# A change to a kernel

A Trainium2 kernel in raw Bass. Each change is traced through the code before it is run; then its result is given, and at the end why.

## The inputs

From the reference program:

~~~python
kernel_name = 'mk_macaron_d1_jaxref_r8_3e8491'
~~~

The reference program's inputs, by name, type and shape:

~~~text
L0_attn_x: float32 [8, 256, 256]
L0_attn_wq_idx: float32 [256, 2048]
L0_attn_wk_idx: float32 [256, 128]
L0_attn_w_iw: float32 [256, 16]
L0_attn_wq: float32 [256, 2048]
L0_attn_wk: float32 [256, 128]
L0_attn_wv: float32 [256, 128]
L0_attn_wo: float32 [2048, 256]
L0_ffn_gate_w: float32 [256, 8]
L0_ffn_w_gate: float32 [8, 256, 176]
L0_ffn_w_up: float32 [8, 256, 176]
L0_ffn_w_down: float32 [8, 176, 256]
L0_ffn_sw_gate: float32 [256, 352]
L0_ffn_sw_up: float32 [256, 352]
L0_ffn_sw_down: float32 [352, 256]
~~~

## The kernel

This version passes the check below. Parts that the changes do not touch are left out, as marked.

~~~python
import numpy as np
import concourse.bass as bass
import concourse.mybir as mybir
from collections import Counter
from contextlib import ExitStack
T = 2048
D = 256
NG = 4
GT = 512
NH = 16
NE = 8
HE = 176
NT = 39
BLOCK = 2432
PLACES = ([4608 + BLOCK * e for e in range(8)], [0, 2432, 4864, 8192, 10624, 13056, 16384, 18816])
ROOM = 2176
SPARE = NE * ROOM
BATCHES = (((0, 1), (2, 3)), ((0, 1), (2,), (3,)))
NEG = -1e30
MARK = -3e38
SCALE = float(128) ** -0.5
EPS = 1e-5
TILES = [(b, h, 384 * b + 128 * h, 128 * (h + 1)) for b in range(2) for h in range(2)]
def order():
    pend = []
    def bring(*names):
        return [("bring", q) for q in names]
    def split(eh, el, *names):
        return [("split", q, eh, el) for q in names]
    def norm(key, g, at, eng):
        return [(p, key, 4 * g, 4, at) for p in ("stats", "rough", "moments")] + [("centre", key, g, at, eng)]
    def part(n, q):
        return ("ex", n, q // 2, q % 2)
    def collect(n, *tiles):
        pend.extend(tiles)
        return [("collect", n, i) for i in tiles]
    def add(n, k):
        out = [("add", n, i) for i in pend[:k]]
        del pend[:k]
        return out
    def scatters(n, *groups):
        return [("scatter", n, i) for g in groups for i in range(4 * g, 4 * g + 4)]
    def shared(n, groups, fills):
# ... lines 44 to 69 left out
            yield from fills(j)
    def prefetch(n):
        return [("fetch", n, j) for j in range(4)]
    yield from [("load", "x0"), ("load", "ident"), ("load", "gw"), ("load", "iw"), ("load", "upper"), ("load", "row0")]
    yield from bring(("sh", 0, 0)) + [("load", "x1")] + bring(("sh", 0, 1))
    yield from [("load", "x2"), ("load", "x3"), ("blank", 0)]
    yield from norm("m0", 0, 0, "dve")
    yield from split("act", "dve", ("sh", 0, 0)) + [("gates",)]
    yield ("flip", "m0", 0, 6, 7)
    yield ("logits", 0, 0, 6)
    yield from split("act", "dve", ("sh", 0, 1)) + bring(("sh", 0, 2))
    yield from [(p, "m0", 4, 12, 4) for p in ("stats", "rough", "moments")] + [("centre", "m0", 1, 4, "act")]
    yield ("flip", "m0", 1, 4, 5)
    yield ("logits", 0, 1, 7)
    def fill1(s, late):
        if not late:
            if 1 <= s < 9:
                yield from split("act", "dve", part(0, 2 * s - 2), part(0, 2 * s - 1))
            if s < 8:
                yield from bring(part(0, 2 * s), part(0, 2 * s + 1))
        if (s, late) == (0, 0):
            yield from split("act", "dve", ("sh", 0, 2)) + [("centre", "m0", 2, 8, "act"), ("pick", 0, 0), ("sel", 0, 0)]
        elif (s, late) == (0, 1):
            yield ("centre", "m0", 3, 12, "act")
        elif (s, late) == (1, 0):
            yield from [("count", 0, 0, 6), ("place", 0, 0, 6)] + scatters(0, 0, 1)
        elif (s, late) == (1, 1):
            yield ("flip", "m0", 2, 6, 7)
        elif (s, late) == (2, 0):
            yield ("logits", 0, 2, 6)
        elif (s, late) == (2, 1):
            yield ("flip", "m0", 3, 6, 7)
        elif (s, late) == (3, 0):
            yield from [("logits", 0, 3, 6), ("pick", 0, 1), ("sel", 0, 1)]
        elif (s, late) == (4, 0):
            yield from [("count", 0, 1, 7), ("place", 0, 1, 7)] + scatters(0, 2, 3) + [("tables", 0)]
        elif (s, late) == (5, 0):
            yield from [("offs", 0, 6), ("zfill", 0)]
        elif (s, late) == (6, 0):
            yield ("slots", 0)
        elif (s, late) == (9, 1):
            yield from prefetch(0)
    yield from shared(0, [0, 2, 3], fill1)
    def fill2(j):
        if j == 3:
            yield ("choose", 0)
        names = [("sm", 0), ("sm", 1)] + [("wqi", k) for k in range(2, 8)]
        if j >= 6 and j % 4 == 2:
            i = (j - 6) // 4
            if i and i <= len(names):
                yield from split("pool", "pool", names[i - 1])
            if i < len(names):
                yield from bring(names[i])
    yield from sparse(0, fill2)
    def fill3(s, late):
        if not late:
            if s == 0:
                yield from collect(0, 0, 1, 2, 3)
            rest = [("wqi", 0), ("wqi", 1), ("sm", 2)]
            if s < 3:
                yield from bring(rest[s])
            if 1 <= s < 4:
                yield from split("act", "dve", rest[s - 1])
        elif s >= 2:
            yield from add(0, 1 if s < 4 else 2)
# ... lines 135 to 138 left out
    def weigh(name):
        return bring(name) + split("pool", "pool", name)
    def early(h):
        if h == 0:
            yield from collect(0, 4)
# ... lines 144 to 169 left out
    def begin_topk(g):
        left.extend((what, g, b, r) for b in range(2) for what, r in [("best", r) for r in range(4)] + [("mask", 0)])
        return [("causal", g, 0), ("causal", g, 1)]
    def drip(k):
        out = left[:k]
        del left[:k]
        return out
    nextq = [0]
    def ahead_to(U):
        while nextq[0] <= min(U, 63):
            yield ("q", nextq[0])
            nextq[0] += 1
# ... lines 182 to 202 left out
        at = lambda g: [(p, "m1", 4 * g, 4, 4 * g) for p in ("stats", "rough", "moments")]
# ... lines 204 to 209 left out
        elif U in (44, 45, 46):
# ... lines 211 to 306 left out
    def fill4(s, late):
# ... lines 308 to 311 left out
                yield from bring(part(1, 2 * s + 6), part(1, 2 * s + 7))
        if (s, late) == (0, 0):
            yield from norm("m1", 3, 12, "dve")
        elif (s, late) == (1, 0):
            yield ("flip", "m1", 3, 6, 7)
        elif (s, late) == (2, 0):
            yield from [("logits", 1, 3, 6), ("pick", 1, 2), ("sel", 1, 2)]
# ... lines 319 to 327 left out
    yield from sparse(1, lambda j: [("choose", 1)] if j == 3 else [])
    def fill5(s, late):
        if late:
            yield from collect(1, *range(4 * s, min(4 * s + 4, 16)))
            if s:
                yield from add(1, 4)
    yield from shared(1, [3], fill5)
    yield from add(1, 16)
def buffer(key, g):
    return {"m0": (0, 1, 2, 3), "a": (1, 1, 1, 1), "q": (4, 4, 4, 4), "m1": (1, 0, 1, 0)}[key][g]
def slot(key, g):
    return {"m0": (0, 1, 2, 3), "a": (0, 1, 1, 1), "q": (0, 0, 0, 1), "m1": (4, 5, 0, 1)}[key][g]
def turned(which, g):
    return "q" if which and g in (1, 2) else "a"
def task(st):
    n, g, i = st[1:4]
    return 3 * ((0, 3, 1, 2), (0, 1, 2, 3))[n][g] + i
# ... lines 345 to 373 left out
    n, at, whole = Counter(), {}, {}
    left = {}
    for st in stages:
        at[st] = dict(n)
# ... lines 378 to 403 left out
    def __init__(self, e):
        self.e, self.had = e, {}
    def wait_ge(self, sem, value):
        if value > self.had.get(sem.name, 0):
            self.e.wait_ge(sem, value)
            self.had[sem.name] = value
def macaron_kernel(nc, x, cst_in, row_in, gw_in, wsh_in, wex_in, wqi_in, ws_in, wiw_in, wq_in, wo_in, out):
# ... lines 411 to 415 left out
    ALU = mybir.AluOpType
    ACT = mybir.ActivationFunctionType
    AX = mybir.AxisListType
    stages = list(order())
    at, whole = tally(stages)
    ctx = ExitStack()
    with ctx:
        def sb(name, shape, dt=f32, stack=ctx):
            return stack.enter_context(nc.sbuf_tensor(name, shape, dt))
        def dram(name, shape, dt=f32):
            return nc.dram_tensor(name, shape, dt, kind="Internal").ap()
        def carve(arena, o, shape):
            v = arena[:, o:o + int(np.prod(shape))]
            if len(shape) == 2:
                v = v.rearrange("p (a b) -> p a b", b=shape[1])
            elif len(shape) == 3:
                v = v.rearrange("p (a b c) -> p a b c", b=shape[1], c=shape[2])
            return v
        def f(ap):
            return ap.bitcast(f32)
        X = sb("X", [128, 16, D])
        with ExitStack() as fs:
            XN23 = sb("XN23", [128, 2, 4, D], f32, fs)
        RT = sb("RT", [128, 7168], f32r)
        RR = sb("RR", [128, 24064], f32r)
        R1 = RR[:, 0:21504]
        stage = sb("stage", [128, 2, 768])
# ... lines 443 to 445 left out
        ident = sb("ident", [128, 128])
        onesb = sb("onesb", [128, 128], bf16)
        upperb = sb("upperb", [128, 128], bf16)
        SEL = sb("SEL", [128, 16, NE], bf16)
        TOT = sb("TOT", [128, 4, NE], bf16)
        XI = sb("XI", [128, 2, 16], u32)
        YI = sb("YI", [128, 2, 16], u32)
        OFF = sb("OFF", [1, NT], i32)
        ROWS = sb("ROWS", [1, NT], i32)
        CNTR = sb("CNTR", [1, NE], i32)
# ... lines 456 to 458 left out
        PA = sb("PA", [128, 2816])
        st6 = sb("st", [128, 16, 6])
        mv = sb("mv", [128, 16, 2])
        nt = sb("nt", [128, 16, 4])
        PS = [ctx.enter_context(nc.psum_tensor(f"ps{i}", [128, 512], f32)) for i in range(8)]
        XG = [dram(f"xg{n}", [SPARE + 128, D]) for n in range(2)]
        YD = [dram(f"yd{n}", [128 * NT, D]) for n in range(2)]
        XN = carve(PA, 0, (4, D))
# ... lines 467 to 480 left out
        class Work:
            def __init__(self, FA, RA):
                F = lambda o, *shape: carve(FA, o, shape)
                self.XS = [F(256 * k, D) for k in range(5)]
                self.YS = F(1280, 4, D)
                self.SM, self.TM = F(2304, 2, GT), F(3328, 2, GT)
                self.S, self.G = F(2304, 2, 176), F(2656, 2, 176)
                self.GA = F(0, 4, 2, D)
                self.GH, self.GL = carve(RA, 0, (3, GT)), carve(RA, 1536, (3, GT))
                self.XTH, self.XTL = carve(RA, 0, (3, D)), carve(RA, 768, (3, D))
                self.GTH, self.GTL = carve(RA, 1536, (2, D)), carve(RA, 2048, (2, D))
        with ExitStack() as fs:
            M0 = Work(sb("FA1", [128, 4352], f32, fs), sb("RA1", [128, 3072], f32r, fs))
        with ExitStack() as fs:
            A = lambda name, shape, dt=f32: sb(name, shape, dt, fs)
            SP = A("SP", [128, 2, 2, 384])
            W = [PA[:, 2048:2816], A("W", [128, 768])]
            PTH = R1[:, 16384:17152].rearrange("p (h n) -> p h n", h=2)
            PTL = R1[:, 17152:17920].rearrange("p (h n) -> p h n", h=2)
            OH, OL = R1[:, 17920:18432], R1[:, 18432:18944]
            QIH = R1[:, 18944:19200].rearrange("p (b n) -> p b n", b=2)
            QIL = R1[:, 19200:19456].rearrange("p (b n) -> p b n", b=2)
            QH = R1[:, 19456:20480].rearrange("p (r b n) -> p r b n", r=4, b=2)
            QL = R1[:, 20480:21504].rearrange("p (r b n) -> p r b n", r=4, b=2)
            QF = A("QF", [128, 4, 2, 128])
            KF = A("KF", [128, 2, 128])
            KH, KL = A("KH", [128, GT], f32r), A("KL", [128, GT], f32r)
            VH, VL = A("VH", [128, 4, 128], f32r), A("VL", [128, 4, 128], f32r)
            M8 = A("M8", [128, 4, 8])
            NB, SM, RC = (A(q, [128, 2, 4]) for q in ("NB", "SM", "RC"))
            KIH, KIL = A("KIH", [128, GT], f32r), A("KIL", [128, GT], f32r)
            R = A("R", [128, 2, 384])
            IW = A("IW", [128, 4, NH])
            I, IM = PA[:, 0:768], PA[:, 768:1536]
            KIF, QIF = carve(PA, 1536, (2, 128)), carve(PA, 1792, (2, 128))
        with ExitStack() as fs:
            M1 = Work(sb("FA", [128, 4352], f32, fs), sb("RA", [128, 3072], f32r, fs))
        MOE = [M0, M1]
        NORMED = [XN, xn, XN23[:, 0], XN23[:, 1], carve(stage[:].rearrange("p a b -> p (a b)"), 0, (4, D))]
        SLOTS = [(xh[:, k], xl[:, k]) for k in range(2)]
        SLOTS += [(carve(a_, o, (2, GT)), carve(a_, o + 1024, (2, GT)))
                  for a_, o in ((RT, 2048), (RT, 4096), (RT, 4608), (RR, 21504))]
        names = ["x0", "x1", "x2", "x3", "ident", "upper", "gw", "iwl", "row", "full0", "full1", "hi_act", "hi_pool",
                 "lo_dve", "lo_pool", "ones", "upperb", "blank", "rstd", "xn_dve", "xn_act", "xn_pool", "xt", "xh",
                 "ghi", "gates", "gate", "selected", "cnt", "xi", "cntr", "offc", "offp", "off", "yi", "shifted", "expd", "raised",
                 "weights", *(f"sct{g}" for g in range(4)), "zf",
# ... lines 527 to 532 left out
        S = {q: ctx.enter_context(nc.semaphore(f"s_{q}")) for q in names}
        block = ctx.enter_context(nc.Block())
        def weight(name):
            what, k = name[0], name[-1]
            if what == "sm":
                return ws_in[:, 256 * k:256 * k + 256], 256, (RR[:, 23552:24064] if k == 2 else
                                                              RT[:, 6144 + 512 * k:6656 + 512 * k])
            if what == "sh":
                return wsh_in[k], 768, (RR, RT)[name[1]][:, 1536 * k:1536 * k + 1536]
            if what == "ex":
                _, n, e, p = name
                w, o = (704, 0) if p == 0 else (512, 704)
                a = PLACES[n][e] + 2 * o
                return wex_in[e][:, o:o + w], w, RR[:, a:a + 2 * w]
            if what == "wqi":
                return wqi_in[k], 512, (RR[:, 21504 + 1024 * k:22528 + 1024 * k] if k < 2 else
                                        RT[:, 1024 * k - 2048:1024 * k - 1024])
            src, arena = {"wq": (wq_in, R1), "wo": (wo_in, R1[:, 8192:16384])}[what]
            return src[k], 512, arena[:, 1024 * k:1024 * k + 1024]
        stored = {st[1]: (st[3], at[st].get(("lo", st[3]), 0) + 1) for st in stages if st[0] == "split"}
        landed = {st[1]: at[st].get("bring", 0) for st in stages if st[0] == "bring"}
        by_place = {k: q for q, k in landed.items()}
        def lo_of(name):
            eng, value = stored[name]
            return S["lo_" + eng], value
        def fetches(n, j):
            k = j % 5
            return n * len(range(k, NT, 5)) + j // 5 + 1
        def stores(n, j):
            k = j % 4
            return n * len(range(k, NT, 4)) + j // 4 + 1
        def collects(n, i):
            return 4 * n + i // 4 + 1
        GU = [st for st in stages if st[0] == "gu"]
        FLIP = {st[1:3]: st for st in stages if st[0] == "flip"}
        LOGITS = {st[1:3]: st for st in stages if st[0] == "logits"}
        LAST = [[st for st in stages if st[0] == "count" and st[1] == m][-1] for m in range(2)]
        OFFS = [st for st in stages if st[0] == "offs"]
        PLACED = {(st[1], g): at[st].get("place", 0) + 1 for st in stages if st[0] == "place" for g in BATCHES[st[1]][st[2]]}
        CENTRED = {st[1:3]: (S["xn_" + st[4]], at[st].get(("xn", st[4]), 0) + 1) for st in stages if st[0] == "centre"}
        def drained(st, bank):
            return S[f"bank{bank}"], at[st].get(("bank", bank), 0) + 1
        def tm_done(c):
            if c < 0:
                return S["bank2"], 0
            return drained(GU[c], 2 + c % 2)
        def x_split(key, g):
            return [drained(FLIP[key, g], b) for b in FLIP[key, g][3:5]]
        def x_unread(key, g):
            if key == "m0":
                return S["gu"], 0
            if key == "a":
                return (S["gu"], (6, 24)[g]) if g < 2 else (S["qip"], 16 * g)
            if key == "q":
                return S["qp"], 16 * g
            return ((S["qip"], 64), (S["qip"], 64), (S["qp"], 48), (S["qp"], 64))[g]
        @block.tensor
        def _(e):
            t = Lane(e)
            regs = {}
            def three(o, pairs, first=True, last=True):
                seq = [q for lh, ll, rh, rl in pairs for q in ((lh, rh), (lh, rl), (ll, rh))]
                for i, (a, c) in enumerate(seq):
                    ins = e.matmul(o, a, c, start=first and i == 0, stop=last and i == len(seq) - 1,
                                   skip_group_check=True)
                return ins
            def plain(o, a, c, start=True, stop=True):
                return e.matmul(o, a, c, start=start, stop=stop, skip_group_check=True)
            def split_x(w, o, h, key, g):
                H, L = SLOTS[slot(key, g)]
                return [(w[:, o + 128 * dc:o + 128 * dc + 128], w[:, h + o + 128 * dc:h + o + 128 * dc + 128],
                         H[:, dc, :], L[:, dc, :]) for dc in range(2)]
            def narrow(bank, key, g, w, k):
                H, L = SLOTS[slot(key, g)]
                for i in range(4):
                    o, tok = 2 * k * i, slice(128 * i, 128 * i + 128)
                    for dc in range(2):
                        plain(PS[bank][:, o:o + 2 * k], H[:, dc, tok], w[:, dc, :], dc == 0, False)
                        ins = plain(PS[bank][:, o:o + k], L[:, dc, tok], w[:, dc, 0:k], False, dc == 1)
                return ins
            def products(bank, b, F, H, L, KXF, KXH, KXL):
                o, kb = PS[bank], slice(256 * b, 256 * b + 256)
                plain(o[:, 0:128], F[:, b, :], KXF[:, b, :])
                return three(o[:, 128:384], [(H[:, b, :], L[:, b, :], KXH[:, kb], KXL[:, kb])])
            for st in stages:
                kind, a, n = st[0], st[1:], at[st]
                def free(bank):
                    t.wait_ge(S[f"bank{bank}"], n.get(("bank", bank), 0))
                    if bank >= 4:
                        t.wait_ge(S["xres"], n.get("emptied", 0))
# ... lines 623 to 672 left out
                elif kind == "down":
# ... lines 674 to 676 left out
                    GH, GL = MOE[m].GH, MOE[m].GL
# ... lines 678 to 696 left out
                elif kind == "hidden":
# ... lines 698 to 707 left out
                    for dc in range(2):
                        H, L = (v[:, j % 3, 128 * dc:128 * dc + 128] for v in (MOE[m].XTH, MOE[m].XTL))
# ... lines 710 to 722 left out
                elif kind == "sink":
# ... lines 724 to 728 left out
                    for z in range(2):
                        H, L = (v[0:88, j % 2, 128 * z:128 * z + 128] for v in (MOE[m].GTH, MOE[m].GTL))
# ... lines 731 to 734 left out
                elif kind == "project":
# ... lines 736 to 741 left out
                    H, L = SLOTS[slot(key, g)]
# ... lines 743 to 780 left out
                elif kind == "l":
# ... lines 782 to 787 left out
                    F, H, L = (QF[:, h % 4], QH[:, h % 4], QL[:, h % 4]) if g < 2 else (QIF, QIH, QIL)
# ... lines 789 to 791 left out
                elif kind == "scores":
                    U = a[0]
# ... lines 794 to 803 left out
                elif kind == "flip_p":
                    U = a[0]
# ... lines 806 to 813 left out
                elif kind == "pv":
                    U = a[0]
# ... lines 816 to 826 left out
                elif kind == "wo":
                    U = a[0]
# ... lines 829 to 848 left out
        def _(e):
            t = Lane(e)
            def copy(o, i):
                return e.activation(o, i, ACT.Copy)
            for st in stages:
                kind, a, n = st[0], st[1:], at[st]
                if kind == "flip":
                    key, g = a[0:2]
                    t.wait_ge(*x_unread(key, g))
                    for dc, bank in enumerate(a[2:4]):
                        t.wait_ge(S["xt"], 2 * n.get("flip", 0) + 1 + dc)
                        copy(SLOTS[slot(key, g)][0][:, dc, :], PS[bank][:, :]).then_inc(S["xh"], 1)
                elif kind == "gates":
                    t.wait_ge(S["gw"], 16)
                    copy(gws[:, :, 0:NE], gw).then_inc(S["ghi"], 1)
                    t.wait_ge(S["iwl"], 16)
                    copy(wiws[:, :, 0:NH], wiw).then_inc(S["ghi"], 1)
                elif kind == "centre" and a[3] == "act":
                    key, g, o, _ = a
                    t.wait_ge(S["rstd"], n["moments"])
                    t.wait_ge(S["xt"], n.get(("flipped", buffer(key, g)), 0))
                    if key == "a":
                        t.wait_ge(S["sct1"], 128)
                    elif key == "q":
                        t.wait_ge(S["lo_pool"], n[("lo", "pool")])
                    elif (key, g) == ("m1", 1):
                        t.wait_ge(S["bias"], 16)
# ... lines 876 to 882 left out
                elif kind == "split" and a[1] == "act":
                    name = a[0]
                    _, w, dst = weight(name)
                    p = landed[name]
                    t.wait_ge(S[f"full{p % 2}"], 16 * (p // 2 + 1))
                    if name[0] in ("wqi", "sm"):
                        t.wait_ge(S["sink"], NT)
                    elif name[0] == "ex" and name[1] == 1:
                        t.wait_ge(S["y"], 64)
                    copy(dst[:, 0:w], stage[:, p % 2, 0:w]).then_inc(S["hi_act"], 1)
                elif kind == "choose":
                    t.wait_ge(S["shifted"], a[0] + 1)
                    e.activation(EX, EX, ACT.Exp).then_inc(S["expd"], 1)
                    e.activation(m2, m2, ACT.Exp).then_inc(S["raised"], 1)
                elif kind == "gu":
# ... lines 898 to 901 left out
                    t.wait_ge(S["sink"], n.get("sink", 0))
                    e.activation(MOE[m].SM[:, s % 2, :], PS[s % 2][:, :], ACT.Silu).then_inc(S[f"bank{s % 2}"], 1)
                elif kind == "gh":
                    m, g, i = a
                    s, c = task(st), n.get("gh", 0)
                    t.wait_ge(*tm_done(c))
                    t.wait_ge(S["down"], c - 2)
                    copy(MOE[m].GH[:, s % 3, :], MOE[m].TM[:, s % 2, :]).then_inc(S["gh"], 1)
                elif kind == "turn_x":
                    m, j = a
# ... lines 912 to 914 left out
                    if j == 0:
                        t.wait_ge(S["down"], n["down"])
                    copy(MOE[m].XTH[:, j % 3, :], PS[j % 2][:, 0:256]).then_inc(S["xth"], 1)
                elif kind == "hidden":
                    m, j = a
# ... lines 920 to 922 left out
                    if j == 0:
                        t.wait_ge(*tm_done(n["gu"] - 1))
                    e.activation(MOE[m].S[:, j % 2, :], PS[2 + j % 2][:, 0:176], ACT.Silu).then_inc(S["sil"], 1)
                elif kind == "turn_g":
                    m, j = a
                    c = NT * m + j
                    t.wait_ge(S["tg"], c + 1)
                    t.wait_ge(S["sink"], c - 1)
                    copy(MOE[m].GTH[0:88, j % 2, :], PS[4 + j % 2][0:88, 0:256]).then_inc(S["gth"], 1)
                elif kind == "sink" and a[1] % 2 == 0:
                    m, j = a
                    t.wait_ge(S["sink"], NT * m + j + 1)
                    t.wait_ge(S[f"yst{j % 4}"], 16 * (stores(m, j) - 1))
                    copy(MOE[m].YS[:, j % 4, :], PS[6][:, 0:256]).then_inc(S["bank6"], 1)
                elif kind == "attention":
                    t.wait_ge(S["down"], n["down"])
# ... lines 939 to 943 left out
                elif kind == "project":
                    which, g = a
                    c = n.get("project", 0)
                    XF, XH = ((KIF, KIH), (KF, KH))[which]
# ... lines 948 to 961 left out
                elif kind in ("qi", "q"):
                    if kind == "qi":
# ... lines 964 to 966 left out
                        if g < 2:
                            F, H = QF[:, h % 4], QH[:, h % 4]
                            t.wait_ge(S["lgp"], 2 * (c - 3))
                        else:
                            F, H = QIF, QIH
                            t.wait_ge(S["lgp"], 2 * c)
                    else:
                        c = a[0]
                        h = c % 16
                        F, H = QF[:, h % 4], QH[:, h % 4]
# ... lines 977 to 990 left out
                elif kind == "scores":
                    U = a[0]
# ... lines 993 to 1001 left out
                elif kind == "flip_p":
                    U = a[0]
# ... lines 1004 to 1007 left out
                elif kind == "pv":
                    U = a[0]
# ... lines 1010 to 1013 left out
        def _(e):
# ... lines 1015 to 1017 left out
            def then(ins):
                own[0] += 1
                ins.then_inc(S["dve"], 1)
                return own[0]
            def after(value):
                t.wait_ge(S["dve"], value)
            def tt(o, p, q, alu):
                return e.tensor_tensor(o, p, q, alu)
            def ts(o, i, p, q, o1, o2=ALU.bypass):
                return e.tensor_scalar(o, i, p, q, o1, o2) if q is not None else e.tensor_scalar(o, i, p, None, o1)
            for st in stages:
                kind, a, n = st[0], st[1:], at[st]
                def x_ready(key, g):
                    if key == "m0":
                        t.wait_ge(S[f"x{g}"], 16)
                    else:
                        t.wait_ge(S["xres"], whole[0 if key == "a" else "a", g])
# ... lines 1035 to 1077 left out
                elif kind == "centre" and a[3] == "dve":
                    key, g, o, _ = a
                    t.wait_ge(S["rstd"], n["moments"])
                    t.wait_ge(S["xt"], n.get(("flipped", buffer(key, g)), 0))
                    if key == "a":
# ... lines 1083 to 1089 left out
                elif kind == "split" and a[2] == "dve":
                    name = a[0]
                    _, w, dst = weight(name)
                    p = landed[name]
                    t.wait_ge(S["hi_" + a[1]], n.get(("hi", a[1]), 0) + 1)
                    tt(dst[:, w:2 * w], stage[:, p % 2, 0:w], f(dst[:, 0:w]),
                       ALU.subtract).then_inc(S["lo_dve"], 1)
                elif kind == "flip":
                    key, g = a[0:2]
                    H, L = SLOTS[slot(key, g)]
                    for dc, bank in enumerate(a[2:4]):
                        t.wait_ge(S["xh"], 2 * n.get("flip", 0) + 1 + dc)
                        tt(L[:, dc, :], PS[bank][:, :], f(H[:, dc, :]), ALU.subtract).then_inc(S[f"bank{bank}"], 1)
                elif kind == "logits":
                    m, g, bank = a
                    t.wait_ge(S["gate"], n.get("logits", 0) + 1)
                    if m:
                        t.wait_ge(S["lgp"], 128)
                        t.wait_ge(S["bias"], 16)
                        t.wait_ge(S["weights"], 1)
                    two = PS[bank][:, 0:64].rearrange("p (t k e) -> p t k e", k=2, e=NE)
                    t.wait_ge(S["dve"], own[0])
                    c = then(e.tensor_copy(LG[:, 4 * g:4 * g + 4, :], two[:, :, 0, :]))
                    after(c)
                    tt(LG[:, 4 * g:4 * g + 4, :], LG[:, 4 * g:4 * g + 4, :], two[:, :, 1, :], ALU.add).then_inc(
                        S[f"bank{bank}"], 1)
                elif kind in ("pick", "sel"):
# ... lines 1117 to 1122 left out
                    for g in groups:
                        b = LOGITS[m, g]
                        t.wait_ge(*drained(b, b[3]))
                    t.wait_ge(S["row"], 16 * (m + 1))
                    after(own[0])
                    for src, top, one in ((LG, m1, O1),) if kind == "pick" else ((MS, m2, O2),):
# ... lines 1129 to 1325 left out
                elif kind == "project":
                    which, g = a
                    c = n.get("project", 0)
                    XH, XL = ((KIH, KIL), (KH, KL))[which]
# ... lines 1330 to 1351 left out
                elif kind in ("qi", "q"):
                    if kind == "qi":
                        g, h = a
                        H, L = (QH[:, h % 4], QL[:, h % 4]) if g < 2 else (QIH, QIL)
                        t.wait_ge(S["qih"], 16 * g + h + 1)
                    else:
                        H, L = QH[:, a[0] % 4], QL[:, a[0] % 4]
# ... lines 1359 to 1405 left out
                elif kind == "scores":
                    U = a[0]
# ... lines 1408 to 1421 left out
                elif kind == "scale":
                    U = a[0]
# ... lines 1424 to 1427 left out
                elif kind == "flip_p":
                    U = a[0]
# ... lines 1430 to 1433 left out
                elif kind == "pv":
                    U = a[0]
                    t.wait_ge(S["oh"], U + 1)
                    tt(OL, PS[5][:, :], f(OH), ALU.subtract).then_inc(S["bank5"], 1)
                elif kind == "wo" and a[0] % 16 >= 14:
                    U = a[0]
# ... lines 1440 to 1446 left out
        def _(e):
            t = Lane(e)
            own = [0]
            def then(ins):
                own[0] += 1
                ins.then_inc(S["pool"], 1)
                t.wait_ge(S["pool"], own[0])
            def gather(dst, src, idx):
                return e.indirect_dma_start(out=dst, out_offset=None, in_=src,
                                            in_offset=bass.IndirectOffsetOnAxis(ap=idx, axis=0))
            for st in stages:
                kind, a, n = st[0], st[1:], at[st]
                if kind == "blank":
                    m = a[0]
                    if m == 0:
                        e.memset(onesb[:], 1.0).then_inc(S["ones"], 1)
                    else:
                        t.wait_ge(S["y"], 64)
                    e.memset(MOE[m].XS[4], 0.0).then_inc(S["blank"], 1)
                elif kind == "centre" and a[3] == "pool":
                    key, g, o, _ = a
                    t.wait_ge(S["rstd"], n["moments"])
                    t.wait_ge(S["xt"], n.get(("flipped", buffer(key, g)), 0))
                    for i in range(4):
# ... lines 1471 to 1473 left out
                elif kind == "split":
                    name, eh, el = a
                    _, w, dst = weight(name)
                    p = landed[name]
                    if eh == "pool":
                        t.wait_ge(S[f"full{p % 2}"], 16 * (p // 2 + 1))
                        if name[0] in ("sm", "wqi"):
                            t.wait_ge(S["gu"], 18)
                            for g in range(4):
                                t.wait_ge(S[f"sct{g}"], 128)
                        elif name[0] == "sh":
                            t.wait_ge(S["lgp"], 128)
                        elif name[0] == "ex":
                            t.wait_ge(S["qp"], 64)
                        e.tensor_copy(dst[:, 0:w], stage[:, p % 2, 0:w]).then_inc(S["hi_pool"], 1)
                    if el == "pool":
                        t.wait_ge(S["hi_" + eh], n.get(("hi", eh), 0) + 1)
                        e.tensor_tensor(dst[:, w:2 * w], stage[:, p % 2, 0:w], f(dst[:, 0:w]),
                                        ALU.subtract).then_inc(S["lo_pool"], 1)
                elif kind == "scatter":
                    m, i = a
# ... lines 1495 to 1501 left out
                elif kind == "collect":
                    m, i = a
                    k = i % 4
                    for b in range(4):
                        t.wait_ge(S[f"yst{b}"], 16 * (m + 1) * len(range(b, NT, 4)))
                    t.wait_ge(S["yi"], m + 1)
                    t.wait_ge(S["sink"], NT * (m + 1))
                    if i >= 4:
                        t.wait_ge(S["xres"], at["add", m, i - 4]["xres"] + 2)
                    for r in range(2):
                        gather(MOE[m].GA[:, k, r, :], YD[m], YI[:, r, i:i + 1]).then_inc(S[f"ga{k}{r}"], 16)
                elif kind == "attention":
                    t.wait_ge(S["down"], n["down"])
# ... lines 1515 to 1525 left out
                elif kind == "scale":
                    U = a[0]
# ... lines 1528 to 1536 left out
        def _(e):
# ... lines 1538 to 1547 left out
            for st in stages:
                kind, a, n = st[0], st[1:], at[st]
                if kind == "load":
                    dst, src, sem = loads[a[0]]
                    if a[0] == "row1":
                        t.wait_ge(S["lgp"], 128)
                        t.wait_ge(*drained(("scores", 47), 1))
                        t.wait_ge(*drained(("scores", 47), 2))
                    e.dma_start(dst, src).then_inc(S[sem], 16)
                elif kind == "bring":
                    src, w, _ = weight(a[0])
                    p = n.get("bring", 0)
                    if p >= 2:
                        t.wait_ge(*lo_of(by_place[p - 2]))
                    if a[0] == ("sh", 1, 0):
                        t.wait_ge(S["xt"], 2 * at[FLIP["q", 2]]["flip"] + 2)
                    e.dma_start(stage[:, p % 2, 0:w], src).then_inc(S[f"full{p % 2}"], 16)
                elif kind == "zfill":
                    m = a[0]
                    t.wait_ge(S["blank"], m + 1)
                    c = LAST[m]
                    t.wait_ge(*drained(c, c[3]))
                    for x_ in range(NE):
                        row = e.value_load(CNTR[0:1, x_:x_ + 1], min_val=0, max_val=SPARE - 128)
                        e.dma_start(XG[m][bass.ds(row, 128), :], MOE[m].XS[4]).then_inc(S["zf"], 16)
                    e.dma_start(XG[m][SPARE:SPARE + 128, :], MOE[m].XS[4]).then_inc(S["zf"], 16)
                elif kind == "fetch":
                    m, j = a
                    for g in range(4):
                        t.wait_ge(S[f"sct{g}"], 128 * (m + 1))
                    t.wait_ge(S["zf"], 144 * (m + 1))
                    t.wait_ge(*drained(OFFS[m], OFFS[m][2]))
                    if j >= 5:
                        t.wait_ge(S["tx"], NT * m + j - 4)
                    row = e.value_load(ROWS[0:1, j:j + 1], min_val=0, max_val=SPARE)
                    e.dma_start(MOE[m].XS[j % 5], XG[m][bass.ds(row, 128), :]).then_inc(S[f"xs{j % 5}"], 16)
                elif kind == "sink":
                    m, j = a
                    t.wait_ge(*drained(st, 6 + j % 2))
                    e.dma_start(YD[m][128 * j:128 * j + 128, :], MOE[m].YS[:, j % 4, :]).then_inc(S[f"yst{j % 4}"], 16)
                if kind in ("down", "add") and st[1] == 1:
                    g = st[2] if kind == "down" else st[2] // 4
# ... lines 1590 to 1595 left out
def kernel(**inputs):
# ... lines 1597 to 1601 left out
    def halves(w):
        return w.reshape(2, 128, w.shape[1]).transpose(1, 0, 2)
    def shared(w):
        w = _np.concatenate([w, _np.zeros((D, 32), w.dtype)], axis=1)
        return halves(w).reshape(128, 2, 3, 128).transpose(2, 0, 1, 3).reshape(3, 128, 256)
    down = _np.concatenate([a["ffn_sw_down"], _np.zeros((32, D), a["ffn_sw_down"].dtype)], axis=0).reshape(3, 128, D)
    wsh = _np.concatenate([shared(a["ffn_sw_gate"]), shared(a["ffn_sw_up"]), down], axis=2)
    def by_pairs(w):
        return halves(w).reshape(128, 2, 8, 2, 128).transpose(2, 0, 3, 1, 4).reshape(8, 128, 512)
# ... lines 1611 to 1616 left out
    row = _np.concatenate([less.reshape(64), ROOM * _np.arange(NE), NE - _np.arange(NE), _np.diff(PLACES[0]), [0],
                           _np.diff(PLACES[1]), [0], _np.zeros(24)])
    row = _np.broadcast_to(row, (128, 120)).copy()
# ... lines 1620 to 1636 left out
    for name in arrays:
        arrays[name] = _np.ascontiguousarray(arrays[name])
        args.append(nc.dram_tensor(name, arrays[name].shape, _mybir.dt.from_np(arrays[name].dtype),
                                   kind="ExternalInput").ap())
    args.append(nc.dram_tensor("out_0", (T, D), _mybir.dt.float32, kind="ExternalOutput").ap())
# ... lines 1642 to 1645 left out
~~~

## The check

Each version is built for the chip and then run in the instruction-level simulator with its race detector on. The run must end, and the outputs must be finite and agree with the reference within bounds. A version can fail by a data race, a semaphore race, a deadlock, NaN or inf, wrong values, a read of memory that it has not written, or a refusal by the build. The simulator fills memory that was never written with NaN and refuses most reads of bytes that still belong to an earlier tile. The race detector takes semaphore waits and drains, with what follows from them, as order. Queue order serves between TensorE's matmuls and transposes, except in the row-tile case below; on another engine it does not order a compute instruction's write after an earlier compute instruction's read, whatever the distance. It also counts as data races, when nothing orders them, two engines on one PSUM bank and 32-partition quadrant, reads included; two matmuls from different row tiles of one tiling mode into one bank and quadrant; and two Pool instructions in which different Q7 cores both read or both write the same 16 partitions, the cores being counted from each operand's start partition. A wait on an engine's compute instruction covers its earlier compute instructions. Most reads of SBUF or PSUM bytes last written under another tensor's name are refused, padding included.

## Change 1, to the kernel above

~~~diff
--- before.py
+++ after.py
@@ -70,42 +70,42 @@
             yield from fills(j)
     def prefetch(n):
         return [("fetch", n, j) for j in range(4)]
-    yield from [("load", "x0"), ("load", "ident"), ("load", "gw"), ("load", "iw"), ("load", "upper"), ("load", "row0")]
-    yield from bring(("sh", 0, 0)) + [("load", "x1")] + bring(("sh", 0, 1))
-    yield from [("load", "x2"), ("load", "x3"), ("blank", 0)]
-    yield from norm("m0", 0, 0, "dve")
-    yield from split("act", "dve", ("sh", 0, 0)) + [("gates",)]
-    yield ("flip", "m0", 0, 6, 7)
-    yield ("logits", 0, 0, 6)
-    yield from split("act", "dve", ("sh", 0, 1)) + bring(("sh", 0, 2))
-    yield from [(p, "m0", 4, 12, 4) for p in ("stats", "rough", "moments")] + [("centre", "m0", 1, 4, "act")]
-    yield ("flip", "m0", 1, 4, 5)
-    yield ("logits", 0, 1, 7)
+    parts = [part(0, q) for q in range(16)]
+    yield from [("load", "x0"), ("load", "ident"), ("load", "gw"), ("load", "x1"), ("load", "iw")]
+    yield from bring(("sh", 0, 0)) + [("load", "x2"), ("load", "upper"), ("load", "row0"), ("load", "x3")]
+    yield from bring(("sh", 0, 1), ("sh", 0, 2), *parts) + [("blank", 0)]
+    yield from [("gates",)]
+    yield from [(p, "m0", 4 * g, 4, 4 * g) for g in (0, 1) for p in ("stats",)]
+    yield from [("rough", "m0", 0, 8, 0), ("moments", "m0", 0, 8, 0), ("centre", "m0", 0, 0, "act")]
+    yield from split("act", "dve", ("sh", 0, 0)) + [("centre", "m0", 1, 4, "act"), ("stats", "m0", 8, 4, 8)]
+    yield from [("flip", "m0", 0, 6, 7), ("flip", "m0", 1, 4, 5), ("logits", 0, 0, 6), ("logits", 0, 1, 7)]
+    yield from split("act", "pool", ("sh", 0, 1))
+    yield from [("stats", "m0", 12, 4, 12), ("pick", 0, 0), ("sel", 0, 0)]
     def fill1(s, late):
         if not late:
-            if 1 <= s < 9:
-                yield from split("act", "dve", part(0, 2 * s - 2), part(0, 2 * s - 1))
-            if s < 8:
-                yield from bring(part(0, 2 * s), part(0, 2 * s + 1))
+            yield from split("act", "pool" if s < 3 else "dve", *([("sh", 0, 2)] + parts[:1] if s == 0 else
+                                                                  parts[2 * s - 1:2 * s + 1] if s < 8 else parts[15:][s - 8:]))
         if (s, late) == (0, 0):
-            yield from split("act", "dve", ("sh", 0, 2)) + [("centre", "m0", 2, 8, "act"), ("pick", 0, 0), ("sel", 0, 0)]
+            yield ("count", 0, 0, 4)
+            yield from [("rough", "m0", 8, 8, 8), ("moments", "m0", 8, 8, 8)]
+            yield from [("place", 0, 0, 4)]
         elif (s, late) == (0, 1):
-            yield ("centre", "m0", 3, 12, "act")
+            yield from [("centre", "m0", 2, 8, "act"), ("centre", "m0", 3, 12, "act")]
         elif (s, late) == (1, 0):
-            yield from [("count", 0, 0, 6), ("place", 0, 0, 6)] + scatters(0, 0, 1)
+            yield ("flip", "m0", 2, 6, 7)
         elif (s, late) == (1, 1):
-            yield ("flip", "m0", 2, 6, 7)
+            yield ("logits", 0, 2, 6)
         elif (s, late) == (2, 0):
-            yield ("logits", 0, 2, 6)
+            yield from scatters(0, 0, 1)
         elif (s, late) == (2, 1):
             yield ("flip", "m0", 3, 6, 7)
-        elif (s, late) == (3, 0):
+        elif (s, late) == (3, 1):
             yield from [("logits", 0, 3, 6), ("pick", 0, 1), ("sel", 0, 1)]
-        elif (s, late) == (4, 0):
+        elif (s, late) == (4, 1):
             yield from [("count", 0, 1, 7), ("place", 0, 1, 7)] + scatters(0, 2, 3) + [("tables", 0)]
-        elif (s, late) == (5, 0):
+        elif (s, late) == (5, 1):
             yield from [("offs", 0, 6), ("zfill", 0)]
-        elif (s, late) == (6, 0):
+        elif (s, late) == (7, 0):
             yield ("slots", 0)
         elif (s, late) == (9, 1):
             yield from prefetch(0)
@@ -312,7 +312,7 @@
                 yield from bring(part(1, 2 * s + 6), part(1, 2 * s + 7))
         if (s, late) == (0, 0):
             yield from norm("m1", 3, 12, "dve")
-        elif (s, late) == (1, 0):
+        elif (s, late) == (1, 1):
             yield ("flip", "m1", 3, 6, 7)
         elif (s, late) == (2, 0):
             yield from [("logits", 1, 3, 6), ("pick", 1, 2), ("sel", 1, 2)]
@@ -481,6 +481,7 @@
         class Work:
             def __init__(self, FA, RA):
                 F = lambda o, *shape: carve(FA, o, shape)
+                self.XF = F(0, 2304)
                 self.XS = [F(256 * k, D) for k in range(5)]
                 self.YS = F(1280, 4, D)
                 self.SM, self.TM = F(2304, 2, GT), F(3328, 2, GT)
@@ -516,11 +517,12 @@
         with ExitStack() as fs:
             M1 = Work(sb("FA", [128, 4352], f32, fs), sb("RA", [128, 3072], f32r, fs))
         MOE = [M0, M1]
+        SHELF = [stage[:, 0, :], stage[:, 1, :], M0.XF[:, 0:768], M0.XF[:, 768:1536]]
         NORMED = [XN, xn, XN23[:, 0], XN23[:, 1], carve(stage[:].rearrange("p a b -> p (a b)"), 0, (4, D))]
         SLOTS = [(xh[:, k], xl[:, k]) for k in range(2)]
         SLOTS += [(carve(a_, o, (2, GT)), carve(a_, o + 1024, (2, GT)))
                   for a_, o in ((RT, 2048), (RT, 4096), (RT, 4608), (RR, 21504))]
-        names = ["x0", "x1", "x2", "x3", "ident", "upper", "gw", "iwl", "row", "full0", "full1", "hi_act", "hi_pool",
+        names = ["x0", "x1", "x2", "x3", "ident", "upper", "gw", "iwl", "row", "full0", "full1", "full2", "full3", "hi_act", "hi_pool",
                  "lo_dve", "lo_pool", "ones", "upperb", "blank", "rstd", "xn_dve", "xn_act", "xn_pool", "xt", "xh",
                  "ghi", "gates", "gate", "selected", "cnt", "xi", "cntr", "offc", "offp", "off", "yi", "shifted", "expd", "raised",
                  "weights", *(f"sct{g}" for g in range(4)), "zf",
@@ -550,8 +552,14 @@
             src, arena = {"wq": (wq_in, R1), "wo": (wo_in, R1[:, 8192:16384])}[what]
             return src[k], 512, arena[:, 1024 * k:1024 * k + 1024]
         stored = {st[1]: (st[3], at[st].get(("lo", st[3]), 0) + 1) for st in stages if st[0] == "split"}
-        landed = {st[1]: at[st].get("bring", 0) for st in stages if st[0] == "bring"}
-        by_place = {k: q for q, k in landed.items()}
+        landed, held, used = {}, {}, Counter()
+        for st in stages:
+            if st[0] == "bring":
+                early = st[1][0] in ("sh", "ex") and st[1][1] == 0
+                k = len(landed) % (4 if early else 2)
+                landed[st[1]] = (k, used[k] + 1, held.get(k))
+                used[k] += 1
+                held[k] = st[1]
         def lo_of(name):
             eng, value = stored[name]
             return S["lo_" + eng], value
@@ -563,6 +571,10 @@
             return n * len(range(k, NT, 4)) + j // 4 + 1
         def collects(n, i):
             return 4 * n + i // 4 + 1
+        def room(name, w):
+            return SHELF[landed[name][0]][:, 0:w]
+        def arrived(name):
+            return S[f"full{landed[name][0]}"], 16 * landed[name][1]
         GU = [st for st in stages if st[0] == "gu"]
         FLIP = {st[1:3]: st for st in stages if st[0] == "flip"}
         LOGITS = {st[1:3]: st for st in stages if st[0] == "logits"}
@@ -883,13 +895,12 @@
                 elif kind == "split" and a[1] == "act":
                     name = a[0]
                     _, w, dst = weight(name)
-                    p = landed[name]
-                    t.wait_ge(S[f"full{p % 2}"], 16 * (p // 2 + 1))
+                    t.wait_ge(*arrived(name))
                     if name[0] in ("wqi", "sm"):
                         t.wait_ge(S["sink"], NT)
                     elif name[0] == "ex" and name[1] == 1:
                         t.wait_ge(S["y"], 64)
-                    copy(dst[:, 0:w], stage[:, p % 2, 0:w]).then_inc(S["hi_act"], 1)
+                    copy(dst[:, 0:w], room(name, w)).then_inc(S["hi_act"], 1)
                 elif kind == "choose":
                     t.wait_ge(S["shifted"], a[0] + 1)
                     e.activation(EX, EX, ACT.Exp).then_inc(S["expd"], 1)
@@ -1090,9 +1101,8 @@
                 elif kind == "split" and a[2] == "dve":
                     name = a[0]
                     _, w, dst = weight(name)
-                    p = landed[name]
                     t.wait_ge(S["hi_" + a[1]], n.get(("hi", a[1]), 0) + 1)
-                    tt(dst[:, w:2 * w], stage[:, p % 2, 0:w], f(dst[:, 0:w]),
+                    tt(dst[:, w:2 * w], room(name, w), f(dst[:, 0:w]),
                        ALU.subtract).then_inc(S["lo_dve"], 1)
                 elif kind == "flip":
                     key, g = a[0:2]
@@ -1462,7 +1472,7 @@
                         e.memset(onesb[:], 1.0).then_inc(S["ones"], 1)
                     else:
                         t.wait_ge(S["y"], 64)
-                    e.memset(MOE[m].XS[4], 0.0).then_inc(S["blank"], 1)
+                    e.memset(MOE[m].YS[:, 3, :], 0.0).then_inc(S["blank"], 1)
                 elif kind == "centre" and a[3] == "pool":
                     key, g, o, _ = a
                     t.wait_ge(S["rstd"], n["moments"])
@@ -1474,9 +1484,8 @@
                 elif kind == "split":
                     name, eh, el = a
                     _, w, dst = weight(name)
-                    p = landed[name]
                     if eh == "pool":
-                        t.wait_ge(S[f"full{p % 2}"], 16 * (p // 2 + 1))
+                        t.wait_ge(*arrived(name))
                         if name[0] in ("sm", "wqi"):
                             t.wait_ge(S["gu"], 18)
                             for g in range(4):
@@ -1485,10 +1494,10 @@
                             t.wait_ge(S["lgp"], 128)
                         elif name[0] == "ex":
                             t.wait_ge(S["qp"], 64)
-                        e.tensor_copy(dst[:, 0:w], stage[:, p % 2, 0:w]).then_inc(S["hi_pool"], 1)
+                        e.tensor_copy(dst[:, 0:w], room(name, w)).then_inc(S["hi_pool"], 1)
                     if el == "pool":
                         t.wait_ge(S["hi_" + eh], n.get(("hi", eh), 0) + 1)
-                        e.tensor_tensor(dst[:, w:2 * w], stage[:, p % 2, 0:w], f(dst[:, 0:w]),
+                        e.tensor_tensor(dst[:, w:2 * w], room(name, w), f(dst[:, 0:w]),
                                         ALU.subtract).then_inc(S["lo_pool"], 1)
                 elif kind == "scatter":
                     m, i = a
@@ -1556,12 +1565,12 @@
                     e.dma_start(dst, src).then_inc(S[sem], 16)
                 elif kind == "bring":
                     src, w, _ = weight(a[0])
-                    p = n.get("bring", 0)
-                    if p >= 2:
-                        t.wait_ge(*lo_of(by_place[p - 2]))
+                    k, _, earlier = landed[a[0]]
+                    if earlier:
+                        t.wait_ge(*lo_of(earlier))
                     if a[0] == ("sh", 1, 0):
                         t.wait_ge(S["xt"], 2 * at[FLIP["q", 2]]["flip"] + 2)
-                    e.dma_start(stage[:, p % 2, 0:w], src).then_inc(S[f"full{p % 2}"], 16)
+                    e.dma_start(room(a[0], w), src).then_inc(S[f"full{k}"], 16)
                 elif kind == "zfill":
                     m = a[0]
                     t.wait_ge(S["blank"], m + 1)
@@ -1569,8 +1578,8 @@
                     t.wait_ge(*drained(c, c[3]))
                     for x_ in range(NE):
                         row = e.value_load(CNTR[0:1, x_:x_ + 1], min_val=0, max_val=SPARE - 128)
-                        e.dma_start(XG[m][bass.ds(row, 128), :], MOE[m].XS[4]).then_inc(S["zf"], 16)
-                    e.dma_start(XG[m][SPARE:SPARE + 128, :], MOE[m].XS[4]).then_inc(S["zf"], 16)
+                        e.dma_start(XG[m][bass.ds(row, 128), :], MOE[m].YS[:, 3, :]).then_inc(S["zf"], 16)
+                    e.dma_start(XG[m][SPARE:SPARE + 128, :], MOE[m].YS[:, 3, :]).then_inc(S["zf"], 16)
                 elif kind == "fetch":
                     m, j = a
                     for g in range(4):
@@ -1579,6 +1588,10 @@
                     t.wait_ge(*drained(OFFS[m], OFFS[m][2]))
                     if j >= 5:
                         t.wait_ge(S["tx"], NT * m + j - 4)
+                    if j == 0 and m == 0:
+                        for name in landed:
+                            if landed[name][0] >= 2:
+                                t.wait_ge(*lo_of(name))
                     row = e.value_load(ROWS[0:1, j:j + 1], min_val=0, max_val=SPARE)
                     e.dma_start(MOE[m].XS[j % 5], XG[m][bass.ds(row, 128), :]).then_inc(S[f"xs{j % 5}"], 16)
                 elif kind == "sink":
~~~

### Trace

1. Hunks in the diff's order.
 - Prologue and `fill1`: all 16 `part(0, q)` brings are issued up front. Norm stages are regrouped as (0,8) and (8,8), and `centre` m0 g0 moves to ACT. Flips use 6,7 and 4,5, logits 6 and 7, the first count and place bank 4. Some lo splits move to Pool, and later stages slip half a step or more.
 - `fill4`: `flip m1 3` moves from (1,0) to (1,1), banks 6,7.
 - `Work.XF` and `SHELF`: four landing places, two in `stage`, two in `FA1` columns 0:768 and 768:1536. New semaphores `full2`, `full3`.
 - `landed`, `held`, `room`, `arrived` replace the parity of p in the ACT, DVE and Pool splits and in `bring`.
 - `blank` and `zfill` use `YS[:, 3, :]` instead of `XS[4]`.
 - `fetch` j=0, m=0 gains waits on the lo splits of shelves 2 and 3.

2. Shelf numbers. `k = len(landed) % (4 if early else 2)`. Early names are 3 sh and 16 parts, places 0..18. sh0,1,2 take k=0,1,2; part0 takes 3; part1 is place 4, k=0, with `held[0]` = sh0; part15 is place 18, k=2, earlier = place 14 = part11. The next name, place 19, takes k=1 with `held[1]` = place 17; place 20 takes k=0 after place 16. Each bring waits `lo_of(earlier)`, the last reader of the same shelf.

3. Are the full semaphores unambiguous? sh0 expects full0 ≥ 16, part1 full0 ≥ 32. The DMA of part1 is issued only after the lo of sh0, which followed `hi_act`, which followed full0 ≥ 16. Two DMAs on one full semaphore are thus never in flight together, and the Trainium skill's DMA page warning about a shared semaphore does not apply. The hi copy is also covered, because lo waits `hi_` first. No semaphore race there.

4. Widths and legality: `XF = F(0, 2304)` gives a two-dimensional view; `SHELF[2][:, 0:w]` with w up to 768 stays inside columns 0:1536. ACT copy, DVE and Pool read SBUF fp32; Pool touches no PSUM. The bytes are written by DMA as `FA1` and read as `FA1`, so the name agrees.

5. Does every part get split once? s=0: sh2 and part0. s=1: `parts[1:3]`. s=2: `parts[3:5]`. s=7: `parts[13:15]`. s=8: `parts[15:][0:]`, part15. s=9: empty. sh0 and sh1 are split in the prologue. Every name once, in landing order. `stored` takes the engine from `st[3]`, so Pool values for sh1, sh2 and parts 0 to 4 follow Pool's own count.

6. Can the sync queue deadlock now that brings precede `zfill`? All x loads stand before sh1, so `stats` for 8 and 12 cannot starve. `gw`, `iw`, `upper`, `row0` are also before the first blocking bring, which is part1. Part1 waits sh0's lo on DVE, after the stats, rough and moments work on x0 and x1, among others. Place 18 waits part11's lo at s=6. Stages before it include centres, flips, logits, counts, scatters and offs; none of the printed waits among them is on `zf`. The scatter body is left out; its Pool splits all precede the first scatter at (2,0), since s=2 yields its splits first, so even a wait there would not hold back a lo that Pool owes. No cycle shows.

7. `FA1` reuse: `XS[0..4]` covers 0:1280 and `YS[0]` 1280:1536, both under shelves 2 and 3. Can a fetch overwrite part15's shelf? Fetch starts at (9,1), and at j=0 sync runs `t.wait_ge(*lo_of(name))` for every name with k ≥ 2. Places 2, 6, 10, 14, 18 and 3, 7, 11, 15 are all included, both lo engines too. Later fetches are on the same sequencer behind those waits. `YS[0]` is written by the sink, which follows fetch 0 through xs, PE and the hidden chain. Closed by that new loop.

8. The zero tile: `YS[:, 3, :]` is 2048:2304, beyond XF's used 1536 and below SM at 2304. `zfill` waits `blank`. Sink j=3 overwrites it with an `yst3` wait of only 0. Is it ordered after the zfill reads? Fetch waits `zf` ≥ 144 (9 DMAs of 16) before issue, and sink 3 depends on fetched rows. Ordered. GA spans 0:2048 and does not touch it.

9. The same for m=1: the memset of `M1.YS[3]` waits `y` ≥ 64. Bytes 8192 to 9216 of `FA` fall at W (SP 6144 bytes, then W 3072) if both start at the stack's base. W is read on DVE as `in1` of the attention scores, which precede pv and wo. The incrementing line of `y` is left out; the old `XS[4]` lay in SP and parts of m=1 already wait for the same `y`. Fetch m=1 waits `zf` ≥ 288, issued after blank ≥ 2, so `XS[4]` unblanked is still guarded. Nothing reads `XS[4]` before its fetch.

10. Norm regroup: ACT `centre` g0 and g1 wait `rstd` ≥ `n["moments"]` = 1, whose range is 0:8. g2 and g3 centre at (0,1) with n=2, range 8:16, and stats 8 and 12 stand before it. `CENTRED` takes the engine from the stage, so PE waits `xn_act`. Stage tuples stay distinct, so `at` holds.

11. Flips: g0 on 6,7 then g1 on 4,5, logits on 6 and 7. `free(bank)` waits the bank count, and the ACT flip waits `xt` 2·flip+1+dc in the new order (1,2 then 3,4). The readiness of `LOGITS` and `pick` follows `drained`. Both logits are drained before pick 0. The bank × quadrant rule of the Trainium skill's PSUM page is kept by these counts.

12. Bank 4 for count and place, at (0,0): does a down accumulation lie between or around them? `shared`, `tally` and the down body are left out. Count and place are in one fill call with only rough and moments between, and no down stage has come yet at s=0, so an open down group in bank 4 is not possible then. Later moves, logits (3,1) bank 6, count (4,1) bank 7, offs (5,1) bank 6 and m1 flip (1,1), stay on 6 and 7. Whether down opens 6 or 7 in those half steps cannot be read from the printed lines. A group opened there would lose its partial sum to a new start, giving wrong numbers.

13. Are consumers of moved stages later? Flip 2 at (1,0) follows centre 2 at (0,1). Flip 3 at (2,1), logits 3 and pick 1 at (3,1), count at (4,1), offs and zfill (5,1), slots (7,0), prefetch (9,1): the order is kept. `zfill` waits `LAST` drained; `CNTR` is read after it. `centre` key q waits `lo_pool` at its own count, which now includes the Pool splits.

14. Weighing: every printed shelf, semaphore and zero tile line closes. The riskiest new access is the fetch into `XS` over shelves 2 and 3, closed by the `lo_of` loop at j=0. The remaining doubt is the hidden bank plan of down against banks 6 and 7 at late half steps. The forecast is a pass.

Verdict before the run: it passes the check (chance of passing: 77 in 100).

### Result

The version passed the check.

## Why change 1 passed

A near version failed with a data race:

~~~text
RaceCondition: Single-core race (core 0)
WRITE(FA1) without proper synchronization with prior op READ(FA1) which is DVE instruction #177, but this WRITE is only synchronized with DVE instructions through #159. The current op is SDMA packets on HWDGE queue of SP (qSPDynamicHW) engines 0,1,2,3,4,5,6,7,8,9,10,11,12,13,14,15 (#37 on engine 0).
Prior Instruction I-14340 : DVE TensorTensor wait:S[s_hi_act]>=19 out=[dt.float32r@RR_set+23552:[[24064, 128], [1, 512]]] in=[dt.float32@FA1_set:[[4352, 128], [1, 512]], dt.float32@RR_set+23040:[[24064, 128], [1, 512]]] op=AluOpType.subtract  update:S[s_lo_dve]++1
[cut]
~~~

From that version to this one:

~~~diff
--- before.py
+++ after.py
@@ -1589,4 +1589,8 @@
                     if j >= 5:
                         t.wait_ge(S["tx"], NT * m + j - 4)
+                    if j == 0 and m == 0:
+                        for name in landed:
+                            if landed[name][0] >= 2:
+                                t.wait_ge(*lo_of(name))
                     row = e.value_load(ROWS[0:1, j:j + 1], min_val=0, max_val=SPARE)
                     e.dma_start(MOE[m].XS[j % 5], XG[m][bass.ds(row, 128), :]).then_inc(S[f"xs{j % 5}"], 16)
~~~

The change lands weights in `M0.XF[:, 0:768]` and `M0.XF[:, 768:1536]`, columns of `FA1` that `XS[0]` to `XS[4]` (0:1280) and `YS[0]` (1280:1536) also use. A `fetch` waits on scatters, `zf`, the drained `OFFS` bank and, from j=5, on `tx`. None of these covers the last splits that read those shelves. The guard is the loop at j=0, m=0: `if landed[name][0] >= 2:` then `t.wait_ge(*lo_of(name))`. Each lo waits for its hi copy, so both readers are finished, and later fetches sit behind these waits on the SP sequencer.

Without that loop the near version raced. Its DVE read waits `s_hi_act` >= 19 and writes `RR` from column 23552 with width 512. That is the lo half of part 15: 21632 + 1408 = 23040, plus 512. It is place 18, shelf 2, so it reads `FA1` columns 0:512. The SP DMA was ordered after DVE only through #159, while the read is #177. The message does not name the DMA's target slice. It is likely fetch 0 into `XS[0]`, columns 0:256.

The rule comes from the message: a DMA's write needs proper synchronization with an earlier compute read of the same bytes. The code supplies that order.

On a chip. No chip run of this version is shown, and a pass in the simulator leaves that open.

The trace in hindsight. The forecast was right. Step 7 decided it: it names the overlap of `XS` and `YS[0]` with shelves 2 and 3, and the `lo_of` loop that closes it, which is exactly what the near version lacked. Recounted: part 15 is place 18 on shelf 2, shelf 2 holds places 2, 6, 10, 14, 18 and shelf 3 holds 3, 7, 11, 15, and `zf` reaches 144 and 288. Steps 6, 9, 11 and 12 rest partly on left-out lines: the scatter body, who increments `y`, the matmul bodies, and the `down` bank plan. The pass settles for the simulator the open doubts about banks 6 and 7 in the later half steps and about `M1.YS[3]` over `W`.

To carry over. When a prefetch buffer is laid over an arena that later DMAs fill, find the last compute read of each overlapping slice and check that the first overwriting DMA is ordered after that read, for instance by a wait on that read's own semaphore, on one raised by a later compute instruction of the same engine, or on one raised by an instruction that itself waited for that read, as each lo waits for its hi copy, for every engine that performs such reads.
